# Retiming the next group's decay units, the previous group's MLP and the turn of the routing weights in the pipelined group loop

A Trainium2 kernel in raw Bass, reviewed for correctness before it was run.

## The reference

~~~python
import numpy as np
import jax
import jax.numpy as jnp
def _softmax(x, axis=-1):
    return jax.nn.softmax(x, axis=axis)
def _gelu(x):
    return jax.nn.gelu(x, approximate=True)
def _silu(x):
    return jax.nn.silu(x)
def _sigmoid(x):
    return jax.nn.sigmoid(x)
def _layernorm(x, axis=-1, eps=1e-05):
    m = jnp.mean(x, axis=axis, keepdims=True)
    v = jnp.var(x, axis=axis, keepdims=True)
    return (x - m) / jnp.sqrt(v + eps)
def _scatter_add(tgt, idx, src, axis=0):
    return tgt.at[idx].add(src)
def _segment_sum(src, seg, n):
    return jax.ops.segment_sum(src, seg, n)
kernel_name = 'mk_xattn_ffn_d2_seqx_r8_e5055e'
def setup_inputs(seed: int=0):
    np.random.seed(seed)
    _w = jnp.asarray
    def _rec_inputs():
        import jax
        import jax.numpy as jnp
        _rk = jax.random.key(seed)
        x = -0.0005207 + 1.001 * jax.random.normal(jax.random.fold_in(_rk, 1), (32, 128, 128), jnp.float32)
        _lenS = 128 - jax.random.randint(jax.random.fold_in(_rk, 7), (32,), 0, max(1, 128 // 4) + 1, jnp.int32)
        _lenS2 = 128 - jax.random.randint(jax.random.fold_in(_rk, 8), (32,), 0, max(1, 128 // 4) + 1, jnp.int32)
        _ctx_1024P = jax.random.normal(jax.random.fold_in(_rk, 11), (32, 16, 128), jnp.float32)
        _ctx_1024c = jax.random.dirichlet(jax.random.fold_in(_rk, 511), 0.3 * jnp.ones((16,), jnp.float32), (32, 128))
        _ctx_1024t = jnp.einsum('bsk,bkd->bsd', _ctx_1024c, _ctx_1024P)
        _ctx_1024t = _ctx_1024t * jax.lax.rsqrt(jnp.mean(jnp.square(_ctx_1024t)) + 1e-12) * 0.953939
        ctx_1024 = -0.000514642 + 1.00011 * (_ctx_1024t + 0.3 * jax.random.normal(jax.random.fold_in(_rk, 611), (32, 128, 128), jnp.float32))
        return (x, ctx_1024)
    x, ctx_1024 = _rec_inputs()
    def _L0_xattn_setup():
        import jax, jax.numpy as jnp
        import numpy as np
        DIM = 128
        HEADS = 8
        HEAD_DIM = DIM // HEADS
        TAU = HEAD_DIM ** 0.5
        BS, SEQ = (1, 256)
        key = jax.random.key(seed)
        kq, kk, kv, kb = jax.random.split(key, 4)
        q = jax.random.normal(kq, (BS, SEQ, DIM), jnp.float32)
        k = jax.random.normal(kk, (BS, SEQ, DIM), jnp.float32)
        v = jax.random.normal(kv, (BS, SEQ, DIM), jnp.float32)
        Wi_w = jnp.zeros((HEADS, 3 * DIM), jnp.float32)
        Wi_b = 0.1 * jax.random.normal(kb, (HEADS,), jnp.float32)
        Wf_w = jnp.zeros((HEADS, 3 * DIM), jnp.float32)
        Wf_b = jnp.linspace(3.0, 6.0, HEADS, dtype=jnp.float32)
        gn_w = jnp.ones((DIM,), jnp.float32)
        gn_b = jnp.zeros((DIM,), jnp.float32)
        return {'q': q, 'k': k, 'v': v, 'Wi_w': Wi_w, 'Wi_b': Wi_b, 'Wf_w': Wf_w, 'Wf_b': Wf_b, 'gn_w': gn_w, 'gn_b': gn_b}
    _L0_xattn_all = _L0_xattn_setup()
    _L0_xattn_in = {k: v for k, v in _L0_xattn_all.items() if k in ('Wi_w', 'Wi_b', 'Wf_w', 'Wf_b', 'gn_w', 'gn_b')}
    del _L0_xattn_all
    def _L0_ffn_setup():
        import jax, jax.numpy as jnp
        import numpy as np
        NUM_EXPERTS = 8
        TOP_K = 2
        D_MODEL = 128
        D_FF = 512
        B, S = (2, 256)
        key = jax.random.key(seed)
        k1, k2, k3, k4 = jax.random.split(key, 4)
        scale_in = 1.0 / np.sqrt(D_MODEL)
        scale_ff = 1.0 / np.sqrt(D_FF)
        return {'hidden_states': jax.random.normal(k1, (B, S, D_MODEL), dtype=jnp.float32), 'gate_w': jax.random.normal(k2, (D_MODEL, NUM_EXPERTS), dtype=jnp.float32) * scale_in, 'w1': jax.random.normal(k3, (NUM_EXPERTS, D_MODEL, D_FF), dtype=jnp.float32) * scale_in, 'w2': jax.random.normal(k4, (NUM_EXPERTS, D_FF, D_MODEL), dtype=jnp.float32) * scale_ff}
    _L0_ffn_all = _L0_ffn_setup()
    _L0_ffn_in = {k: v for k, v in _L0_ffn_all.items() if k in ('gate_w', 'w1', 'w2')}
    del _L0_ffn_all
    def _L1_xattn_setup():
        import jax, jax.numpy as jnp
        import numpy as np
        HIDDEN = 128
        HEADS = 16
        HEAD_DIM = 64
        key = jax.random.key(seed)
        ks = jax.random.split(key, 7)
        B, Q, K = (2, 256, 512)
        s = 1.0 / np.sqrt(HIDDEN)
        return {'query': jax.random.normal(ks[0], (B, Q, HIDDEN), dtype=jnp.float32), 'key': jax.random.normal(ks[1], (B, K, HIDDEN), dtype=jnp.float32), 'value': jax.random.normal(ks[2], (B, K, HIDDEN), dtype=jnp.float32), 'w_q': jax.random.normal(ks[3], (HIDDEN, HEADS * HEAD_DIM), dtype=jnp.float32) * s, 'w_k': jax.random.normal(ks[4], (HIDDEN, HEADS * HEAD_DIM), dtype=jnp.float32) * s, 'w_v': jax.random.normal(ks[5], (HIDDEN, HEADS * HEAD_DIM), dtype=jnp.float32) * s, 'w_o': jax.random.normal(ks[6], (HEADS * HEAD_DIM, HIDDEN), dtype=jnp.float32) * s}
    _L1_xattn_all = _L1_xattn_setup()
    _L1_xattn_in = {k: v for k, v in _L1_xattn_all.items() if k in ('w_q', 'w_k', 'w_v', 'w_o')}
    del _L1_xattn_all
    def _L1_ffn_setup():
        import jax, jax.numpy as jnp
        import numpy as np
        D_MODEL = 128
        M = 64
        INNER = 16
        key = jax.random.key(seed)
        ks = jax.random.split(key, 9)
        def init(k, shape, fan_in):
            bound = 1.0 / np.sqrt(fan_in)
            return jax.random.uniform(k, shape, jnp.float32, -bound, bound)
        x = jax.random.normal(ks[0], (16, 512, D_MODEL), dtype=jnp.float32)
        Win = init(ks[1], (D_MODEL, M), D_MODEL)
        bin_ = init(ks[2], (M,), D_MODEL)
        W1 = init(ks[3], (M, INNER), 1)
        b1 = init(ks[4], (M, INNER), 1)
        W2 = init(ks[5], (M, INNER), INNER)
        b2 = init(ks[6], (M,), INNER)
        Wout = init(ks[7], (M, D_MODEL), M)
        bout = init(ks[8], (D_MODEL,), M)
        return {'x': x, 'Win': Win, 'bin_': bin_, 'W1': W1, 'b1': b1, 'W2': W2, 'b2': b2, 'Wout': Wout, 'bout': bout}
    _L1_ffn_all = _L1_ffn_setup()
    _L1_ffn_in = {k: v for k, v in _L1_ffn_all.items() if k in ('Win', 'bin_', 'W1', 'b1', 'W2', 'b2', 'Wout', 'bout')}
    del _L1_ffn_all
    return {'x': x, 'ctx_1024': ctx_1024, 'L0_xattn_Wi_w': _L0_xattn_in['Wi_w'], 'L0_xattn_Wi_b': _L0_xattn_in['Wi_b'], 'L0_xattn_Wf_w': _L0_xattn_in['Wf_w'], 'L0_xattn_Wf_b': _L0_xattn_in['Wf_b'], 'L0_xattn_gn_w': _L0_xattn_in['gn_w'], 'L0_xattn_gn_b': _L0_xattn_in['gn_b'], 'L0_ffn_gate_w': _L0_ffn_in['gate_w'], 'L0_ffn_w1': _L0_ffn_in['w1'], 'L0_ffn_w2': _L0_ffn_in['w2'], 'L1_xattn_w_q': _L1_xattn_in['w_q'], 'L1_xattn_w_k': _L1_xattn_in['w_k'], 'L1_xattn_w_v': _L1_xattn_in['w_v'], 'L1_xattn_w_o': _L1_xattn_in['w_o'], 'L1_ffn_Win': _L1_ffn_in['Win'], 'L1_ffn_bin_': _L1_ffn_in['bin_'], 'L1_ffn_W1': _L1_ffn_in['W1'], 'L1_ffn_b1': _L1_ffn_in['b1'], 'L1_ffn_W2': _L1_ffn_in['W2'], 'L1_ffn_b2': _L1_ffn_in['b2'], 'L1_ffn_Wout': _L1_ffn_in['Wout'], 'L1_ffn_bout': _L1_ffn_in['bout']}
def reference(x, ctx_1024, L0_xattn_Wi_w, L0_xattn_Wi_b, L0_xattn_Wf_w, L0_xattn_Wf_b, L0_xattn_gn_w, L0_xattn_gn_b, L0_ffn_gate_w, L0_ffn_w1, L0_ffn_w2, L1_xattn_w_q, L1_xattn_w_k, L1_xattn_w_v, L1_xattn_w_o, L1_ffn_Win, L1_ffn_bin_, L1_ffn_W1, L1_ffn_b1, L1_ffn_W2, L1_ffn_b2, L1_ffn_Wout, L1_ffn_bout):
    import jax
    import jax.numpy as jnp
    def _L0_xattn_ref(q, k, v, Wi_w, Wi_b, Wf_w, Wf_b, gn_w, gn_b):
        import jax, jax.numpy as jnp
        import numpy as np
        DIM = 128
        HEADS = 8
        HEAD_DIM = DIM // HEADS
        TAU = HEAD_DIM ** 0.5
        BS, SEQ = (1, 256)
        bs, seq, dim = q.shape
        gate_in = jnp.concatenate([q, k, v], axis=-1)
        itilde = jnp.einsum('bsd,hd->bhs', gate_in, Wi_w) + Wi_b[None, :, None]
        ftilde = jnp.einsum('bsd,hd->bhs', gate_in, Wf_w) + Wf_b[None, :, None]
        csum = jnp.cumsum(jax.nn.log_sigmoid(ftilde), axis=-1)
        Fmat = csum[..., :, None] - csum[..., None, :]
        mask = jnp.tril(jnp.ones((seq, seq), dtype=bool))
        F_act = jnp.where(mask, Fmat, -jnp.inf)
        Dtilde = F_act + itilde[..., None, :]
        max_d = jnp.max(Dtilde, axis=-1, keepdims=True)
        D = jnp.exp(Dtilde - max_d)
        qh = q.reshape(bs, seq, HEADS, HEAD_DIM).transpose(0, 2, 1, 3)
        kh = k.reshape(bs, seq, HEADS, HEAD_DIM).transpose(0, 2, 1, 3)
        vh = v.reshape(bs, seq, HEADS, HEAD_DIM).transpose(0, 2, 1, 3)
        Ctilde = jnp.einsum('bhid,bhjd->bhij', qh, kh) * D / TAU
        maxit = jnp.maximum(jnp.abs(jnp.sum(Ctilde, axis=-1, keepdims=True)), jnp.exp(-max_d))
        Htilde = jnp.einsum('bhij,bhjd->bhid', Ctilde, vh) / (maxit + 1e-06)
        x = Htilde.transpose(0, 2, 1, 3).reshape(bs * seq, HEADS, HEAD_DIM)
        mean = jnp.mean(x, axis=-1, keepdims=True)
        var = jnp.var(x, axis=-1, keepdims=True)
        xn = (x - mean) / jnp.sqrt(var + 1e-05)
        out = xn.reshape(bs * seq, DIM) * gn_w + gn_b
        return out.reshape(bs, seq, DIM)
    def _L0_ffn_ref(hidden_states, gate_w, w1, w2):
        import jax, jax.numpy as jnp
        import numpy as np
        NUM_EXPERTS = 8
        TOP_K = 2
        D_MODEL = 128
        D_FF = 512
        B, S = (2, 256)
        b, s, d = hidden_states.shape
        x = hidden_states.reshape(-1, d)
        gate_logits = x @ gate_w
        top_vals, top_idx = jax.lax.top_k(gate_logits, TOP_K)
        top_w = jax.nn.softmax(top_vals.astype(jnp.float32), axis=1).astype(x.dtype)
        combine = jnp.einsum('tke,tk->te', jax.nn.one_hot(top_idx, NUM_EXPERTS, dtype=x.dtype), top_w)
        h = jax.nn.relu(jnp.einsum('td,edf->etf', x, w1))
        expert_out = jnp.einsum('etf,efd->etd', h, w2)
        final = jnp.einsum('etd,te->td', expert_out, combine)
        return final.reshape(b, s, d)
    def _L1_xattn_ref(query, key, value, w_q, w_k, w_v, w_o):
        import jax, jax.numpy as jnp
        import numpy as np
        HIDDEN = 128
        HEADS = 16
        HEAD_DIM = 64
        B, Q, _ = query.shape
        Kl = key.shape[1]
        scale = HEAD_DIM ** (-0.5)
        q = (query @ w_q).reshape(B, Q, HEADS, HEAD_DIM).transpose(0, 2, 1, 3)
        k = (key @ w_k).reshape(B, Kl, HEADS, HEAD_DIM).transpose(0, 2, 1, 3)
        v = (value @ w_v).reshape(B, Kl, HEADS, HEAD_DIM).transpose(0, 2, 1, 3)
        scores = jnp.einsum('bhqd,bhkd->bhqk', q, k) * scale
        attn = jax.nn.softmax(scores, axis=-1)
        out = jnp.einsum('bhqk,bhkd->bhqd', attn, v)
        out = out.transpose(0, 2, 1, 3).reshape(B, Q, HEADS * HEAD_DIM)
        return out @ w_o
    def _L1_ffn_ref(x, Win, bin_, W1, b1, W2, b2, Wout, bout):
        import jax, jax.numpy as jnp
        import numpy as np
        D_MODEL = 128
        M = 64
        INNER = 16
        s = jnp.einsum('btd,dm->btm', x, Win) + bin_
        h = jax.nn.relu(s[..., None] * W1 + b1)
        g = jnp.einsum('btmh,mh->btm', h, W2) + b2
        out = jnp.einsum('btm,md->btd', g, Wout) + bout
        return out
    x = x + _L0_xattn_ref(_layernorm(x, axis=-1), ctx_1024, ctx_1024, L0_xattn_Wi_w, L0_xattn_Wi_b, L0_xattn_Wf_w, L0_xattn_Wf_b, L0_xattn_gn_w, L0_xattn_gn_b)
    x = x + _L0_ffn_ref(_layernorm(x, axis=-1), L0_ffn_gate_w, L0_ffn_w1, L0_ffn_w2)
    x = x + _L1_xattn_ref(_layernorm(x, axis=-1), ctx_1024, ctx_1024, L1_xattn_w_q, L1_xattn_w_k, L1_xattn_w_v, L1_xattn_w_o)
    x = x + _L1_ffn_ref(_layernorm(x, axis=-1), L1_ffn_Win, L1_ffn_bin_, L1_ffn_W1, L1_ffn_b1, L1_ffn_W2, L1_ffn_b2, L1_ffn_Wout, L1_ffn_bout)
    return x
_drawn_inputs = setup_inputs
def setup_inputs(seed=0):
    import zlib
    import numpy as np
    out = dict(_drawn_inputs(seed))
    spreads = {'L0_xattn_Wi_w': (0.0, 0.1),
     'L0_xattn_Wf_w': (0.0, 0.1),
     'L0_xattn_gn_w': (1.0, 0.2),
     'L0_xattn_gn_b': (0.0, 0.1)}
    factors = {'L0_xattn_Wi_b': 64.0, 'L1_ffn_bin_': 23.641}
    for name, (base, spread) in spreads.items():
        noise = np.random.default_rng([zlib.crc32(name.encode()), seed]).standard_normal(out[name].shape)
        drawn = base * np.exp(spread * noise) if base else spread * noise
        out[name] = jnp.asarray(drawn.astype(out[name].dtype))
    for name, factor in factors.items():
        out[name] = (out[name] * factor).astype(out[name].dtype)
    return out
~~~

## The kernel before

This version passed the check below.

Parts that the change does not touch are left out, as marked.

~~~python
from contextlib import ExitStack
import concourse.bass as bass
from concourse import mybir
F32 = mybir.dt.float32
F32R = mybir.dt.float32r
BF16 = mybir.dt.bfloat16
U32 = mybir.dt.uint32
ALU = mybir.AluOpType
ACT = mybir.ActivationFunctionType
AX = mybir.AxisListType.X
P = 128
G = 4
T = G * P
H0, D0 = 8, 16
E0, F0 = 8, 512
FC = F0 // P
NU = E0 * FC
H1, D1 = 16, 64
HQ = 4
NK = (H1 // HQ) * G
MI = 8
ROW2 = 32
BIG = 1e30
UNIT_AT = [16, 18, 20, 22, 24, 26]
LAG = 3
HS_AT = {21: 0, 25: 1, 31: 2}
MLP_AT = 8
EPS = 1e-5
class Group:
    def __init__(self, base, off=0):
        self.base, self.off = base, off
    def count(self, per, n):
        return self.base * per + (self.off * per + n)
    def known(self):
        return isinstance(self.base, int)
    def shift(self, d):
        return Group(self.base, self.off + d)
class Signal:
    def __init__(self, sem, per):
        self.sem, self.per = sem, per
    def at(self, g, n=None):
        v = g.count(self.per, self.per if n is None else n)
        return max(v, 0) if isinstance(v, int) else v
class Chain:
    def __init__(self, signal, eng):
        self.s, self.eng = signal, eng
    def begin(self, g):
        self.g, self.n = g, 0
    def link(self, ins):
        self.n += 1
        ins.then_inc(self.s.sem, 1)
        self.eng.wait_ge(self.s.sem, self.s.at(self.g, self.n))
    def end(self):
        assert self.n == self.s.per, (self.n, self.s.per)
def build(nc, x, ctx_in, Wi_w, Wi_b, Wf_w, Wf_b, gn_w, gn_b, gate_w, w1, w2, w_q, w_k, w_v, w_o,
          Win, bin_, W1, b1, W2, b2, Wout, bout, out):
    NG = x.shape[0] // G
    x_g = x.rearrange("(g b) s d -> g s b d", b=G)
    c_g = ctx_in.rearrange("(g b) s d -> g s b d", b=G)
    out_g = out.rearrange("(g b) s d -> g s b d", b=G)
    with ExitStack() as es:
        def sb(name, shape, dt=F32):
            return es.enter_context(nc.sbuf_tensor(name, shape, dt))
        def sig(name, per):
            return Signal(es.enter_context(nc.semaphore(name)), per)
        bank = [es.enter_context(nc.psum_tensor(f"bank{i}", [P, T], F32)) for i in range(8)]
        UP = bank[0:3]
        YB = bank[3:5]
        TB = bank[5]
        XB = bank[6]
        HB = bank[7]
        PTB = [XB, UP[2]]
        KB = [[UP[1], UP[0], UP[2], UP[0]]] + [[UP[1], UP[0], TB, UP[2]]] * 3
        ident = sb("ident", [P, P])
        ident_bf = sb("ident_bf", [P, P], BF16)
        causal = sb("causal", [P, P], BF16)
        sel = sb("sel", [ROW2 * 2, 8, P], F32R)
        headmask = sb("headmask", [P, H0])
        expert_no = sb("expert_no", [P, G, E0])
        neg_half, eps_col = sb("neg_half", [P, 32]), sb("eps_col", [P, 32])
        spare = sb("spare", [1, 1])
        keep = sb("keep", [H0, T])
        drop = sb("drop", [H0, T])
        wg = sb("wg", [ROW2 * 2, 3 * P])
        wgx = sb("wgx", [P, ROW2 * 2])
        wgc = sb("wgc", [P, ROW2 * 2])
        gbias = sb("gbias", [ROW2 * 2, 1])
        gnw = sb("gnw", [P, P])
        gnb = sb("gnb", [P, P])
        wgate = sb("wgate", [P, E0])
        w1h, w1l = sb("w1h", [P, E0, F0], F32R), sb("w1l", [P, E0, F0], F32R)
        w2h, w2l = sb("w2h", [P, NU, P], F32R), sb("w2l", [P, NU, P], F32R)
        wqk_h, wqk_l = sb("wqk_h", [P, H1, P], F32R), sb("wqk_l", [P, H1, P], F32R)
        wvo_h, wvo_l = sb("wvo_h", [P, H1, P], F32R), sb("wvo_l", [P, H1, P], F32R)
        f_inh, f_inl = sb("f_inh", [P, MI * P], F32R), sb("f_inl", [P, MI * P], F32R)
        f_bias = sb("f_bias", [P, MI])
        f_out = sb("f_out", [P, MI, P])
        f_last = sb("f_last", [P, P])
        x0, c0 = sb("x0", [P, G, P]), sb("c0", [P, G, P])
        xh = sb("xh", [P, G, P])
        xhT, cT = sb("xhT", [P, G, P]), sb("cT", [P, G, P])
        caug = sb("caug", [P, G, H0, D0 + 1])
        irow, frow = sb("irow", [H0, T]), sb("frow", [H0, T])
        trow = sb("trow", [H0, T])
        acat = sb("acat", [P, T])
        mhl = sb("mhl", [ROW2 * 2, G, P], F32R)
        acol, emd = sb("acol", [P, G, H0]), sb("emd", [P, G, H0])
        work = sb("work", [P, 5632])
        qm = work[:, 0:2048].rearrange("p (n h i) -> p n h i", n=2, h=H0)
        ex = work[:, 2048:3072].rearrange("p (n h i) -> p n h i", n=2, h=4)
        pr = work[:, 3072:4608].rearrange("p (n h i) -> p n h i", n=3, h=HQ)
        pts = work[:, 4608:5632].rearrange("p (n h i) -> p n h i", n=2, h=HQ)
        hs = sb("hs", [P, G * H0, D0 + 1])
        hn = work[:, 512:1024].rearrange("p (r d) -> p r d", d=D0)
        hq = work[:, 2048:2560].rearrange("p (r d) -> p r d", d=D0)
        sm = sb("sm", [P, 8, 32])
        stats = [sm[:, 6:8, :].rearrange("p a r -> p (a r)")[:, 6 * G * i:6 * G * i + 6 * G].rearrange("p (b s) -> p b s", s=6)
                 for i in range(2)]
        mv = [sb(f"mv{i}", [P, G, 2]) for i in range(4)]
        rstd = [sb(f"rstd{i}", [P, 32 if i == 4 else G]) for i in range(5)]
        x1, x2, x3 = sb("x1", [P, G, P]), sb("x2", [P, G, P]), sb("x3", [P, G, P])
        xh2T = work[:, 0:512].rearrange("p (b d) -> p b d", b=G)
        x2h, x2l = sb("x2h", [P, T], F32R), sb("x2l", [P, T], F32R)
        logit = sb("logit", [P, G, E0])
        top = sb("top", [P, G, 8])
        topi = sb("topi", [P, G, 8], U32)
        topf = sb("topf", [P, G, 2])
        pe12 = sb("pe12", [P, 4, G])
        comb = sb("comb", [P, 3, G, E0])
        chl = sb("chl", [ROW2 * 2, T], F32R)
        cb = sb("cb", [P, 2, T])
        yacc = sb("yacc", [P, G, P])
        ytmp = sb("ytmp", [P, 2, T])
        uh = sb("uh", [P, HQ, T], F32R)
        ul = sb("ul", [P, HQ, T], F32R)
        cA = sb("cA", [P, G, P])
        cTh, cTl = sb("cTh", [P, G, P], F32R), sb("cTl", [P, G, P], F32R)
        xg = sb("xg", [P, G, P])
        x3h, x3l = sb("x3h", [P, G, P], F32R), sb("x3l", [P, G, P], F32R)
        vv = [cb[:, 0, :], cb[:, 1, :], ytmp[:, 0, :], ytmp[:, 1, :]]
        pm = sb("pm", [P, 3, 3, HQ])
        xh4h, xh4l = (t[:, :, :].rearrange("p b d -> p (b d)") for t in (x3h, x3l))
        fh = work[:, 4608:5632].rearrange("p (n t) -> p n t", n=2)
        res = sb("res", [P, G, P])
        x3b = res
        gate_in = es.enter_context(nc.semaphore("gate_in"))
        affine_in = es.enter_context(nc.semaphore("affine_in"))
        set_pool = es.enter_context(nc.semaphore("set_pool"))
        blank = es.enter_context(nc.semaphore("blank"))
        stage_in = [es.enter_context(nc.semaphore(f"stage_in{i}")) for i in range(6)]
        stage_hi = es.enter_context(nc.semaphore("stage_hi"))
        stage_lo = es.enter_context(nc.semaphore("stage_lo"))
        qk_in = es.enter_context(nc.semaphore("qk_in"))
        vo_in = es.enter_context(nc.semaphore("vo_in"))
        dve_first = es.enter_context(nc.semaphore("dve_first"))
        gates_folded = es.enter_context(nc.semaphore("gates_folded"))
        fold_in = es.enter_context(nc.semaphore("fold_in"))
        set_pe = es.enter_context(nc.semaphore("set_pe"))
        set_act = es.enter_context(nc.semaphore("set_act"))
        set_dve = es.enter_context(nc.semaphore("set_dve"))
        ffn_in = es.enter_context(nc.semaphore("ffn_in"))
        ffn_fold = es.enter_context(nc.semaphore("ffn_fold"))
        ffn_pe = es.enter_context(nc.semaphore("ffn_pe"))
        zeroed = es.enter_context(nc.semaphore("zeroed"))
        x_in, c_in, ca_in = sig("x_in", 16), sig("c_in", 16), sig("ca_in", 16)
        stored = sig("stored", 16)
        ln_var = [sig(f"ln_var{i}", 1) for i in range(5)]
        ln_rstd = [sig(f"ln_rstd{i}", 4 if i == 4 else 1) for i in range(5)]
        dve_ln = [sig(f"dve_ln{i}", 1) for i in range(4)]
        pool_ln = [sig(f"pool_ln{i}", 1) for i in range(5)]
        xh1_ready, xh1_turned, xhT_ready = sig("xh1_ready", 1), sig("xh1_turned", 1), sig("xhT_ready", 1)
        c_turned, cT_ready, caug_ready = sig("c_turned", 1), sig("cT_ready", 1), sig("caug_ready", 1)
        gates_done, gates_read = sig("gates_done", 1), sig("gates_read", 1)
        act_gates, softplus_ready = sig("act_gates", 3), sig("softplus_ready", 1)
        dve_rows = sig("dve_rows", 6)
        acat_ready, acat_turned, acol_ready = sig("acat_ready", 1), sig("acat_turned", 1), sig("acol_ready", 1)
        qm_ready = sig("qm_ready", G)
        d_done, e_added, e_exp = sig("d_done", 2 * G), sig("e_added", 2 * G), sig("e_exp", 2 * G)
        s_done, c_done, h_done = sig("s_done", 2 * G), sig("c_done", 2 * G), sig("h_done", 2 * G)
        hs_ready, dve_gn = sig("hs_ready", G), sig("dve_gn", 9)
        hn_scaled, pool_gn = sig("hn_scaled", 1), sig("pool_gn", 2)
        x1_ready = sig("x1_ready", 1)
        xh2_ready, xh2_turned, xh2T_ready = sig("xh2_ready", 1), sig("xh2_turned", 1), sig("xh2T_ready", 1)
        x2hl_ready, dve_split = sig("x2hl_ready", 1), sig("dve_split", 1)
        logits_done, logits_read = sig("logits_done", 1), sig("logits_read", 1)
        dve_top, top_diff, top_exp = sig("dve_top", 9), sig("top_diff", 1), sig("top_exp", 1)
        comb_ready, comb_turned, chl_ready = sig("comb_ready", 1), sig("comb_turned", 1), sig("chl_ready", 1)
        dve_chl = sig("dve_chl", 1)
        cb_done, cb_ready = sig("cb_done", E0), sig("cb_ready", E0)
        up_done, hh_ready, hl_ready = sig("up_done", NU), sig("hh_ready", NU), sig("hl_ready", NU)
        down_done, ymul = sig("down_done", NU), sig("ymul", E0)
        yadd, y_turned, x2_ready = sig("yadd", E0 - 1), sig("y_turned", 1), sig("x2_ready", 1)
        ca_turned, cth_ready, ctl_ready = sig("ca_turned", 1), sig("cth_ready", 1), sig("ctl_ready", 1)
        xh3_ready, xh3_turned = sig("xh3_ready", 1), sig("xh3_turned", 1)
        x3h_ready, x3l_ready = sig("x3h_ready", 1), sig("x3l_ready", 1)
        u_done, uh_ready, ul_ready = sig("u_done", H1), sig("uh_ready", H1), sig("ul_ready", H1)
        v_done, v_ready = sig("v_done", NK), sig("v_ready", NK)
        a_done, a_max, p_exp = sig("a_done", NK), sig("a_max", NK), sig("p_exp", NK)
        r_ready, p_ready = sig("r_ready", NK), sig("p_ready", NK)
        pt_done, pts_ready, pv_done = sig("pt_done", NK), sig("pts_ready", NK), sig("pv_done", NK)
        x3_ready, x3b_ready = sig("x3_ready", 1), sig("x3b_ready", 1)
        xh4_ready, xh4_turned, xh4h_ready = sig("xh4_ready", 1), sig("xh4_turned", 1), sig("xh4h_ready", 1)
        xh4l_ready = sig("xh4l_ready", 1)
        fu_done, fh_ready, fd_done = sig("fu_done", MI), sig("fh_ready", MI), sig("fd_done", MI)
        res_ready = sig("res_ready", 1)
        selw = ytmp[0:ROW2 * 2, :, :].rearrange("p a (h i) -> p (a h) i", i=P)
        w1row = x1[:, :, :].rearrange("p b d -> p (b d)"), x2[:, :, :].rearrange("p b d -> p (b d)")
        yrow = yacc[:, :, :].rearrange("p b d -> p (b d)")
        win_s, wout_s, b2_rep = yrow[:, 0:64], yrow[0:64, 64:192], yrow[0:64, 192:320]
        bout_row, b2_col = yrow[:, 320:448], yrow[0:64, 448:449]
        bin_c, w1_c, b1_c, w2_c = (logit[:, i, :] for i in range(4))
        wT = work[:, 2048:4096]
        proj_s = [work[:, 0:1024], work[:, 1024:2048], cb[:, :, :].rearrange("p n t -> p (n t)")]
        wo_s = [x3, xg]
        stage = [work[:, 4096:4608], work[:, 4608:5120], work[:, 5120:5632], ytmp[:, 0, :], ytmp[:, 1, :],
                 res[:, :, :].rearrange("p b d -> p (b d)")]
        JB = [YB[0], YB[1], UP[2], HB]
        n_turned = lambda w, half: (2, 4, 10)[w] + half
        n_joined = lambda w, q: (0, 6, 12)[w] + q
        n_low = lambda w, q: 4 * (w - 1) + q + 1
        def joined(t, q):
            return t[:, :, :].rearrange("p (i two) d -> p two i d", two=2)[:, q % 2, 4 * (q // 2):4 * (q // 2) + 4]
# ... lines 223 to 302 left out
        def _(pool):
# ... lines 304 to 382 left out
            def attention(g, more):
                n = g.shift(1)
                rsqrt(2, g, mv[2][:, :, 1])
                for k in range(NK):
                    pool.wait_ge(r_ready.sem, r_ready.at(g, k + 1))
                    gp.tensor_tensor(pr[:, k % 3], pr[:, k % 3],
# ... lines 389 to 419 left out
        def _(act):
# ... lines 421 to 493 left out
            def experts(g, more, prev):
                n, p = g.shift(1), g.shift(-1)
                for u in range(NU):
# ... lines 497 to 506 left out
                    if prev:
                        if u == 7:
                            tokens4(p)
                        if MLP_AT <= u < MLP_AT + MI:
                            mlp_inner(p, u - MLP_AT)
                    if more:
                        if u == 8:
# ... lines 514 to 520 left out
                        elif u == 15:
                            columns(n)
                        if u - 1 in UNIT_AT:
                            decayed(n, UNIT_AT.index(u - 1))
                        if u == 31:
                            decayed(n, 6)
                        if u in HS_AT:
                            head_outputs(n, HS_AT[u])
                    if u == 30:
                        act.wait_ge(ca_turned.sem, ca_turned.at(g))
                        sc.activation(flat(cTh), TB[:, :], ACT.Copy).then_inc(cth_ready.sem, 1)
            def attention(g, more):
# ... lines 533 to 561 left out
                sc.activation(flat(x3h), TB[:, :], ACT.Copy).then_inc(x3h_ready.sem, 1)
                for k in range(NK + LAG):
                    next_q = k % HQ == HQ - 1 and k < NK - 1
                    if k >= LAG:
                        turned(k - LAG)
                    if next_q:
                        for h in range(k + 1, k + 1 + HQ):
                            key_side(h)
                    if k < NK:
                        exponentials(k)
                    if more:
# ... lines 573 to 578 left out
                        elif k == 13:
                            top_weight(n)
                        elif k == NK + 1:
                            inner_high(n, 0)
            def body(g, more, prev):
# ... lines 584 to 625 left out
        def _(dve):
# ... lines 627 to 715 left out
            def head_norm(g, part):
                R = G * H0
# ... lines 718 to 812 left out
            def experts(g, more, prev):
# ... lines 814 to 827 left out
                for u in range(NU):
# ... lines 829 to 833 left out
                    if prev:
# ... lines 835 to 840 left out
                        elif u == 7:
                            tokens4(p)
                        elif u == MLP_AT + MI + 1:
                            result(p)
                    if more:
# ... lines 846 to 849 left out
                        elif 12 <= u <= 14:
                            gate_rows(n, u - 12)
                        if u - 1 in UNIT_AT:
                            weigh(n, UNIT_AT.index(u - 1))
                        if u in UNIT_AT:
                            decay(n, UNIT_AT.index(u))
                    if more and u == 30:
                        decay(n, 6)
# ... lines 858 to 864 left out
            def attention(g, more):
# ... lines 866 to 901 left out
                v.tensor_tensor(flat(x3l), TB[:, :], flat(x3h), ALU.subtract).then_inc(x3l_ready.sem, 1)
                for k in range(NK + 1):
                    next_q = k % HQ == HQ - 1 and k < NK - 1
                    if k < NK:
                        row_max(k)
                    if k >= 1:
                        row_scale(k - 1)
                    if next_q:
                        for h in range(k + 1, k + 1 + HQ):
                            key_side(h)
                    if 2 <= k + 1 < NK:
                        values(k + 1)
                    if more:
# ... lines 915 to 990 left out
        def _(pe):
# ... lines 992 to 1073 left out
            def logits(g):
# ... lines 1075 to 1077 left out
                last.then_inc(logits_done.sem, 1)
            def turn_choice(g):
                pe.wait_ge(logits_read.sem, logits_read.at(g))
                pe.wait_ge(comb_ready.sem, comb_ready.at(g))
                for b in range(G):
                    last = pe.transpose(TB[0:E0, P * b:P * b + P], comb[:, 2, b, :], ident[:])
                last.then_inc(comb_turned.sem, 1)
            def inner(g, c, bank=XB, alone=True):
                if c == 0:
                    pe.wait_ge(xh4l_ready.sem, xh4l_ready.at(g))
                elif alone:
                    pe.wait_ge(fh_ready.sem, fh_ready.at(g, c))
                cols = slice(P * c, P * c + P)
                split(bank[:, :], f_inh[:, cols], f_inl[:, cols], xh4h, xh4l, True, True).then_inc(fu_done.sem, 1)
            def outer(g, c):
                pe.wait_ge(fh_ready.sem, fh_ready.at(g, c + 1))
                for b in range(G):
                    last = pe.matmul(HB[:, P * b:P * b + P], fh[:, c % 2, P * b:P * b + P], f_out[:, c, :],
                                     start=(c == 0 and b == 0), stop=(c == MI - 1), skip_group_check=True)
                last.then_inc(fd_done.sem, 1)
            def up(g, u):
                e, c = u // FC, u % FC
                if u >= 3:
                    pe.wait_ge(hl_ready.sem, hl_ready.at(g, u - 2))
                cols = slice(P * c, P * c + P)
                split(UP[u % 3][:, :], w1h[:, e, cols], w1l[:, e, cols], x2h[:], x2l[:],
                      True, True).then_inc(up_done.sem, 1)
            def experts(g, more, prev):
                n, p = g.shift(1), g.shift(-1)
                def spread(e):
                    if e == 0:
                        pe.wait_ge(chl_ready.sem, chl_ready.at(g))
                    else:
                        pe.wait_ge(cb_ready.sem, cb_ready.at(g, e))
                    if more and e == 2:
                        pe.wait_ge(xhT_ready.sem, xhT_ready.at(n))
                    elif more and e == 3:
                        pe.wait_ge(gates_read.sem, gates_read.at(n))
                        pe.wait_ge(act_gates.sem, act_gates.at(n, 1))
                    elif more and e == 4:
                        pe.wait_ge(acol_ready.sem, acol_ready.at(n))
                    pe.matmul(TB[:, :], sel[:, e, :], chl[:, :], start=True, stop=True).then_inc(cb_done.sem, 1)
                def down(u):
                    e, c = u // FC, u % FC
                    pe.wait_ge(hl_ready.sem, hl_ready.at(g, u + 1))
                    if c == 0 and e >= 2:
                        pe.wait_ge(ymul.sem, ymul.at(g, e - 1))
                    split(YB[e % 2][:, :], w2h[:, u, :], w2l[:, u, :], uh[:, u % 4, :], ul[:, u % 4, :],
                          c == 0, c == FC - 1).then_inc(down_done.sem, 1)
                for u in range(NU + 3):
                    if 3 <= u < NU:
                        up(g, u)
                    if u < NU and u % FC == 1:
                        spread(u // FC)
                    if u >= 3:
                        down(u - 3)
                    if prev:
                        if u == 7:
                            pe.wait_ge(xh4_ready.sem, xh4_ready.at(p))
                            pe.wait_ge(cb_ready.sem, cb_ready.at(g, 2))
                            turn(xg, xh4_turned)
                        if MLP_AT <= u < MLP_AT + MI:
                            inner(p, u - MLP_AT)
                        if MLP_AT < u <= MLP_AT + MI:
                            outer(p, u - MLP_AT - 1)
                    if more:
                        if u == 8:
                            pe.wait_ge(xh1_ready.sem, xh1_ready.at(n))
                            if prev:
                                pe.wait_ge(xh4l_ready.sem, xh4l_ready.at(p))
                            else:
                                pe.wait_ge(cb_ready.sem, cb_ready.at(g, 2))
                            turn(xh, xh1_turned)
                        elif u == 9:
                            pe.wait_ge(c_in.sem, c_in.at(n))
                            pe.wait_ge(cb_ready.sem, cb_ready.at(g, 3))
                            turn(c0, c_turned)
                        elif u == 10:
                            gates(n)
                        elif u == 15:
                            pe.wait_ge(cb_ready.sem, cb_ready.at(g, 4))
                            turn_rows(n)
                        if u in UNIT_AT:
                            k = UNIT_AT.index(u)
                            if k == 0 and prev:
                                pe.wait_ge(fh_ready.sem, fh_ready.at(p))
                            decay_after(n, k)
                            if k == 1 and prev:
                                pe.wait_ge(res_ready.sem, res_ready.at(p))
                            if k:
                                outputs(n, k - 1)
                        if u - 1 in UNIT_AT:
                            scores_after(n, UNIT_AT.index(u - 1))
                    if more and u == 30:
                        decay_after(n, 6)
                        outputs(n, 5)
                    if u == 30:
                        pe.wait_ge(ca_in.sem, ca_in.at(g))
                        pe.wait_ge(cb_ready.sem, cb_ready.at(g, E0))
                        turn(cA, ca_turned)
            def attention(g, more, prev):
                n = g.shift(1)
                def key_side(h):
                    if h == 0:
                        pe.wait_ge(ctl_ready.sem, ctl_ready.at(g))
                        pe.wait_ge(hl_ready.sem, hl_ready.at(g))
                    elif h == HQ - 1:
                        pe.wait_ge(ul_ready.sem, ul_ready.at(g, 2))
                    elif h >= HQ and h % HQ == 0:
                        pe.wait_ge(v_ready.sem, v_ready.at(g, h))
                    elif h >= HQ and h % HQ == HQ - 1:
                        pe.wait_ge(pts_ready.sem, pts_ready.at(g, h - 2 * HQ + 1))
                    split(KB[h // HQ][h % HQ][:, :], wqk_h[:, h, :], wqk_l[:, h, :], flat(cTh), flat(cTl),
                          True, True).then_inc(u_done.sem, 1)
                def scores(k):
                    q, b = k // G, k % G
                    if k == 0:
                        pe.wait_ge(x3l_ready.sem, x3l_ready.at(g))
                    if b == 0:
                        pe.wait_ge(ul_ready.sem, ul_ready.at(g, HQ * (q + 1)))
                    if k == 1:
                        pe.wait_ge(ymul.sem, ymul.at(g))
                    if k >= 2:
                        pe.wait_ge(p_exp.sem, p_exp.at(g, k - 1))
                    cols = slice(P * b, P * b + P)
                    split(YB[k % 2][:, :].rearrange("p (h j) -> p h j", h=HQ), x3h[:, b, :], x3l[:, b, :],
                          uh[:, :, cols], ul[:, :, cols], True, True).then_inc(a_done.sem, 1)
                def values(k):
                    q, b = k // G, k % G
                    if k:
                        pe.wait_ge(v_ready.sem, v_ready.at(g, k))
                    if k == 0:
                        pe.wait_ge(ul_ready.sem, ul_ready.at(g, 1))
                    elif k % HQ == 0:
                        pe.wait_ge(ul_ready.sem, ul_ready.at(g, k + 1))
                    cols = slice(HQ * q, HQ * q + HQ)
                    split(UP[1][:, :].rearrange("p (h j) -> p h j", h=HQ), cTh[:, b, :], cTl[:, b, :],
                          wvo_h[:, cols, :], wvo_l[:, cols, :], True, True).then_inc(v_done.sem, 1)
                def turn_probs(k):
                    pe.wait_ge(p_ready.sem, p_ready.at(g, k + 1))
                    if k >= 2:
                        pe.wait_ge(pts_ready.sem, pts_ready.at(g, k - 1))
                    if k % HQ == 1:
                        pe.wait_ge(ul_ready.sem, ul_ready.at(g, min(HQ * (k // HQ + 2), H1)))
                    for i in range(HQ):
                        last = pe.transpose(PTB[k % 2][:, P * i:P * i + P], pr[:, k % 3, i, :], ident[:])
                    last.then_inc(pt_done.sem, 1)
                def weighted(k):
                    q, b = k // G, k % G
                    if k == 0 and more:
                        pe.wait_ge(hs_ready.sem, hs_ready.at(n))
                    elif k == 0 and prev:
                        pe.wait_ge(res_ready.sem, res_ready.at(g.shift(-1)))
                    pe.wait_ge(pts_ready.sem, pts_ready.at(g, k + 1))
                    pe.wait_ge(v_ready.sem, v_ready.at(g, k + 1))
                    for i in range(HQ):
                        last = pe.matmul(HB[:, P * b:P * b + P], pts[:, k % 2, i, :], vv[k % 4][:, P * i:P * i + P],
                                         start=(k == 0 and i == 0), stop=(q == 3 and i == HQ - 1),
                                         skip_group_check=True)
                    last.then_inc(pv_done.sem, 1)
                key_side(0)
                key_side(1)
                if more:
                    scores_after(n, 6)
                pe.wait_ge(yadd.sem, yadd.at(g))
                turn(yacc, y_turned)
                key_side(2)
                if more:
                    decay_after(n, 7)
                key_side(3)
                values(0)
                if more:
                    outputs(n, 6)
                    scores_after(n, 7)
                values(1)
                pe.wait_ge(x2_ready.sem, x2_ready.at(g))
                pe.wait_ge(xh3_ready.sem, xh3_ready.at(g))
                turn(xg, xh3_turned)
                if more:
                    outputs(n, 7)
                for k in range(NK + LAG):
                    next_q = k % HQ == HQ - 1 and k < NK - 1
                    if LAG <= k < NK + LAG - 1:
                        turn_probs(k - LAG)
                    if k < NK:
                        scores(k)
                    if next_q:
                        for h in range(k + 1, k + 1 + HQ):
                            key_side(h)
                    if 2 <= k + 1 < NK:
                        values(k + 1)
                    if more:
                        if k == NK:
                            pe.wait_ge(x2hl_ready.sem, x2hl_ready.at(n))
                            up(n, 0)
                        elif k == NK + 1:
                            pe.wait_ge(v_ready.sem, v_ready.at(g))
                            up(n, 1)
                        elif k == 15:
                            turn_choice(n)
                    if k == NK + LAG - 2:
                        turn_probs(NK - 1)
                    if k >= LAG:
                        weighted(k - LAG)
                    if more:
                        if k == 11:
                            pe.wait_ge(ul_ready.sem, ul_ready.at(g))
                            pe.wait_ge(xh2_ready.sem, xh2_ready.at(n))
                            turn(xh, xh2_turned)
                        elif k == 12:
                            logits(n)
                        elif k == NK + 2:
                            up(n, 2)
            def body(g, more, prev):
                experts(g, more, prev)
                attention(g, more, prev)
            def prologue():
                g = Group(0)
                turn_gates()
                for w in range(2):
                    for half in range(2):
                        turn_weights(w, half)
                pe.wait_ge(set_act, 1)
                pe.wait_ge(xh1_ready.sem, xh1_ready.at(g))
                turn(xh, xh1_turned)
                join(1, 0)
                join(1, 1)
                pe.wait_ge(c_in.sem, c_in.at(g))
                pe.wait_ge(xhT_ready.sem, xhT_ready.at(g))
                turn(c0, c_turned)
                join(1, 2)
                gates(g)
                join(1, 3)
                for half in range(2):
                    turn_weights(2, half)
                for q in range(4):
                    join(2, q)
                pe.wait_ge(gates_read.sem, gates_read.at(g))
                pe.wait_ge(act_gates.sem, act_gates.at(g, 1))
                turn_rows(g)
                pe.wait_ge(set_dve, n_low(2, 3))
                for k in range(2 * G + 1):
                    if k < 2 * G:
                        if k >= 2:
                            pe.wait_ge(e_added.sem, e_added.at(g, k - 1))
                        decay(g, k, (XB, YB[0])[k % 2])
                        if k >= 2:
                            pe.wait_ge(c_done.sem, c_done.at(g, k - 1))
                        scores0(g, k, (UP[0], UP[1])[k % 2])
                    if k >= 1:
                        outputs(g, k - 1)
                pe.wait_ge(ffn_fold, 1)
                pe.matmul(UP[2][:, 0:P], b2_rep, wout_s, start=True, stop=True).then_inc(ffn_pe, 1)
                pe.wait_ge(xh2_ready.sem, xh2_ready.at(g))
                turn(xh, xh2_turned)
                logits(g)
                pe.wait_ge(x2hl_ready.sem, x2hl_ready.at(g))
                for u in range(3):
                    up(g, u)
                turn_choice(g)
            def epilogue(g):
                pe.wait_ge(xh4_ready.sem, xh4_ready.at(g))
                turn(xg, xh4_turned)
                for c in range(MI + 1):
                    if c < MI:
                        if c >= 2:
                            pe.wait_ge(fh_ready.sem, fh_ready.at(g, c - 1))
                        inner(g, c, (XB, UP[0])[c % 2], alone=False)
                    if c >= 1:
                        outer(g, c - 1)
            run(body, prologue, epilogue, pe)
_INS = ['x', 'ctx_1024', 'L0_xattn_Wi_w', 'L0_xattn_Wi_b', 'L0_xattn_Wf_w', 'L0_xattn_Wf_b', 'L0_xattn_gn_w',
        'L0_xattn_gn_b', 'L0_ffn_gate_w', 'L0_ffn_w1', 'L0_ffn_w2', 'L1_xattn_w_q', 'L1_xattn_w_k',
        'L1_xattn_w_v', 'L1_xattn_w_o', 'L1_ffn_Win', 'L1_ffn_bin_', 'L1_ffn_W1', 'L1_ffn_b1', 'L1_ffn_W2',
        'L1_ffn_b2', 'L1_ffn_Wout', 'L1_ffn_bout']
def kernel(**inputs):
    import numpy as _np
    import concourse.bacc as _bacc
    from concourse import mybir as _mybir
    from concourse.bass_utils import run_bass_kernel_spmd as _run
    nc = _bacc.Bacc("TRN2", target_bir_lowering=False, num_devices=1, dynamic_dma_scratch_size=256)
    arrays, args = {}, []
    for name in _INS:
        a = _np.ascontiguousarray(inputs[name])
        arrays[f"in_{name}_dram"] = a
        args.append(nc.dram_tensor(f"in_{name}_dram", a.shape, _mybir.dt.from_np(a.dtype), kind="ExternalInput").ap())
    shape = arrays["in_x_dram"].shape
    args.append(nc.dram_tensor("out_0_dram", shape, _mybir.dt.float32, kind="ExternalOutput").ap())
    build(nc, *args)
    r = _run(nc, [arrays], core_ids=[0])
    return r.results[0]["out_0_dram"]
~~~

## The change

The kernel overlaps three groups: while group g runs its experts, the previous group's MLP and the next group's decayed attention fill the gaps. The change starts the MLP (`MLP_AT`) and the decay units (`UNIT_AT`) one expert step later, and moves the first two head-output copies (`HS_AT`) along with them. It also moves `turn_choice(n)` on PE from attention step 15 to the end of step 16, so that PE does not stall there on the routing weights. No arithmetic changes.

~~~diff
--- before.py
+++ after.py
@@ -20,12 +20,12 @@
 NK = (H1 // HQ) * G
 MI = 8
 ROW2 = 32
 BIG = 1e30
-UNIT_AT = [16, 18, 20, 22, 24, 26]
+UNIT_AT = [17, 19, 21, 23, 25, 27]
 LAG = 3
-HS_AT = {21: 0, 25: 1, 31: 2}
-MLP_AT = 8
+HS_AT = {22: 0, 26: 1, 31: 2}
+MLP_AT = 9
 EPS = 1e-5
 class Group:
     def __init__(self, base, off=0):
         self.base, self.off = base, off
@@ -1272,10 +1272,8 @@
                             up(n, 0)
                         elif k == NK + 1:
                             pe.wait_ge(v_ready.sem, v_ready.at(g))
                             up(n, 1)
-                        elif k == 15:
-                            turn_choice(n)
                     if k == NK + LAG - 2:
                         turn_probs(NK - 1)
                     if k >= LAG:
                         weighted(k - LAG)
@@ -1285,8 +1283,10 @@
                             pe.wait_ge(xh2_ready.sem, xh2_ready.at(n))
                             turn(xh, xh2_turned)
                         elif k == 12:
                             logits(n)
+                        elif k == NK:
+                            turn_choice(n)
                         elif k == NK + 2:
                             up(n, 2)
             def body(g, more, prev):
                 experts(g, more, prev)
~~~

## The check

The check is the build for the chip, then a run in the instruction-level simulator with its race detector on. The run must end, and the outputs must be finite and agree with the reference within bounds. The ways it can end:

A. it passes
B. a data race: two accesses to the same memory (SBUF, PSUM or DRAM) that nothing orders, a PSUM bank conflict among them
C. a semaphore race: a wait that different increments can meet, or an increment or clear that is not ordered with a wait and can change what the wait sees
D. deadlock or hang: instructions wait on each other for ever, whether the build finds the cycle, the simulator stops, or the run times out
E. NaN or inf turns up in an output or on the way
F. wrong values: finite, but they differ from the reference by more than the check allows
G. a read of memory that was never written or still holds another tile's data, or an access out of bounds
H. the build refuses the kernel: no space, an operand or instruction that the hardware rules do not allow, or a check of the builder such as low-precision accumulation
I. the chip stops the program with an error

## The review, before the run

Only program order changes. In the moved work no wait takes its count from `u`. The main risk is therefore a cyclic wait, followed by an ordering that held only through the old order.

**MLP on XB and HB.** `inner` now runs at u=9..16 and `outer` at u=10..17.
- `inner(c)` waits `fh_ready.at(g, c)`, which ACT raises at step 8+c. `outer(c)` at u=10+c waits `fh_ready` c+1, from ACT step 9+c. Both look backwards.
- At u=8, `turn(xh)` now precedes `inner(p, 0)`. It waits `xh4l_ready` itself, so nothing was borrowed from `inner`.
- At u=9, `spread(2)` waits `xhT_ready` ahead of `inner(p, 0)`. If ACT made `xhT` at step 9 after `mlp_inner`, this would cycle. The old order had the same shape with `inner(p, 1)` and passed.
- ACT now runs `columns(n)` (u=15) before `mlp_inner(7)` (u=16). The PE counterparts, `turn_rows` at 15 and `inner(7)` at 16, swap the same way.

**XB handover to the units.** At u=17 `outer(p, 7)` is emitted, then `fh_ready.at(p)` is awaited, then `decay_after(n, 0)`. All eight MLP reads of XB are finished by then.

**HB handover.** DVE's `result(p)` moves to MLP_AT+MI+1 = 18. PE waits `res_ready` at k=1, u=19, before `outputs(n, 0)`. `result(p)` there needs `fd_done` from PE 17.

**Unit pipeline.**

| Work | Steps |
|---|---|
| PE and DVE decay | 17, 19, …, 27 |
| scores, `decayed`, `weigh` | 18, 20, …, 28 |
| `outputs(0..4)` | 19, …, 27 |
| `outputs(5)` | 30 |

- Unit 6 stays at u=30, two steps after `weigh(5)`. All steps stay below NU=32, so no call is dropped on ACT or DVE.
- Head copy 0 at 22 follows `outputs(1)` at 21. Copy 1 at 26 follows `outputs(3)` at 25. Copy 2 at 31 follows `outputs(5)` at 30.

**Parity against the spreads.** `spread` still falls at 17, 21, 25, 29, the first three now in the same step as a decay rather than a score. If scores used TB, `spread(5)` at 21 would precede `outputs(1)`'s wait. The old schedule would then have left `spread(7)` at 29 with no visible wait after the scores at 27. The attention phase also puts `turn(yacc)` into TB between unit 6's scores and their consumer. Scores therefore appear to share XB with decay, and TB is untouched by the shift.

**Expert loop.** `down(4e)` at u=4e+3 waits `ymul` e-1, several DVE steps back. The two `ytmp` slots leave Pool slack of about one expert if it waits on the later scores before writing `qm` again.

**`turn_choice`.** It writes TB after `logits_read` and `comb_ready`. The next TB write is `spread(0)`, which waits `chl_ready`.
- `comb_ready` could be met at the earlier point, so it can be met later.
- PE now does `weighted(12)`, `turn_probs(13)`, `up(n, 0)` and `weighted(13)` first. None of these may depend on `comb_turned`.
- `weighted(13)` needs ACT's `turned(13)` at step 16, behind `exponentials(15)` and so behind DVE's `row_max(15)`. A DVE wait on `comb_turned` at k≤14 would cycle; at k=15 or 16 it follows `row_max(15)`.
- `top_weight` on ACT is at k=13, which makes a k≤14 wait unlikely.
- `up(n, 0)` needs `x2hl_ready` before the turn. The prologue already uses that order: `up` 0..2, then `turn_choice`.
- The visible ACT chain has nothing between k=13 and NK+1 that could wait on the turn.

**Other items.** Increments per group are unchanged, so no semaphore count shifts. Shapes, dtypes, `start` flags and initialisation are untouched. `fh` (work 4608:5632) does not overlap `ex` (2048:3072).

Least trusted place: the unseen DVE step that reads the turned choice from TB, relative to `row_max(15)` and the x2 split.

A 86%, B 4%, C 1%, D 7%, E 0.5%, F 1%, G 0.3%, H 0.1%, I 0.1%.

Forecast: A

## The result

The version failed with a data race.

~~~text
PsumBankConflict: PSUM bank conflict (core 0): Activation READ(bank5) and the earlier PE WRITE(bank5) both use PSUM bank 5, partitions 0-31, and nothing orders them: the earlier instruction is PE instruction #4710 and engine Activation is only synchronized with PE instructions through #4700. Two engines may not access one 2048-byte PSUM bank within the same 32-partition quadrant at the same time, reads included and whether or not their bytes overlap (here partitions 0-127 on PE and 0-127 on Activation): the bank is one single-ported RAM per partition and the hardware does not arbitrate. On trn2 the NEFF runs to completion and NRT reports TRAINIUM_NC_ERROR_TYPE_PSUM_COLLISION (NRT_EXEC_COMPLETED_WITH_ERR, code 1004), a colliding read can return corrupted data and a colliding Activation or DVE write is mostly dropped; measured for every pairing of a PE write, an Activation read or write and a DVE read or write in one block, clean across quadrants and across banks. Order the two with a semaphore wait, or put them on different banks. (neuron-cc's scheduler fences such pairs, in a pass concourse does not run; Tile serializes the accesses to each PSUM bank.)
Prior Instruction I-5857 :  PE Matmult wait:S[cb_ready]>=58 out=[dt.float32@bank5_set:[[512, 128], [1, 512]]] in=[dt.float32r@chl_set:[[512, 64], [1, 512]], dt.float32r@sel_set+256:[[1024, 64], [1, 128]]] start_tensor_calc=True stop_tensor_calc=True tile_size=(64, 128) tile_position=(0, 0)  update:S[cb_done]++1
Current Instruction I-1575 : ACT Activation wait:S[xh4_turned]>=7 out=[dt.float32r@x3h_set:[[512, 128], [1, 512]]] in=[dt.float32@bank5_set:[[512, 128], [1, 512]], 0, 1, 0] func=ActivationFunctionType.Copy  update:S[xh4h_ready]++1
~~~

## The repair

A later version passed the same check. Against the failing version:

~~~diff
--- before.py
+++ after.py
@@ -1103,18 +1103,20 @@
                 split(UP[u % 3][:, :], w1h[:, e, cols], w1l[:, e, cols], x2h[:], x2l[:],
                       True, True).then_inc(up_done.sem, 1)
             def experts(g, more, prev):
                 n, p = g.shift(1), g.shift(-1)
                 def spread(e):
                     if e == 0:
                         pe.wait_ge(chl_ready.sem, chl_ready.at(g))
                     else:
                         pe.wait_ge(cb_ready.sem, cb_ready.at(g, e))
+                    if prev and not more and e == 2:
+                        pe.wait_ge(xh4l_ready.sem, xh4l_ready.at(p))
                     if more and e == 2:
                         pe.wait_ge(xhT_ready.sem, xhT_ready.at(n))
                     elif more and e == 3:
                         pe.wait_ge(gates_read.sem, gates_read.at(n))
                         pe.wait_ge(act_gates.sem, act_gates.at(n, 1))
                     elif more and e == 4:
                         pe.wait_ge(acol_ready.sem, acol_ready.at(n))
                     pe.matmul(TB[:, :], sel[:, e, :], chl[:, :], start=True, stop=True).then_inc(cb_done.sem, 1)
                 def down(u):
@@ -1267,31 +1269,31 @@
                     if 2 <= k + 1 < NK:
                         values(k + 1)
                     if more:
                         if k == NK:
                             pe.wait_ge(x2hl_ready.sem, x2hl_ready.at(n))
                             up(n, 0)
                         elif k == NK + 1:
                             pe.wait_ge(v_ready.sem, v_ready.at(g))
                             up(n, 1)
+                        elif k == 15:
+                            turn_choice(n)
                     if k == NK + LAG - 2:
                         turn_probs(NK - 1)
                     if k >= LAG:
                         weighted(k - LAG)
                     if more:
                         if k == 11:
                             pe.wait_ge(ul_ready.sem, ul_ready.at(g))
                             pe.wait_ge(xh2_ready.sem, xh2_ready.at(n))
                             turn(xh, xh2_turned)
                         elif k == 12:
                             logits(n)
-                        elif k == NK:
-                            turn_choice(n)
                         elif k == NK + 2:
                             up(n, 2)
             def body(g, more, prev):
                 experts(g, more, prev)
                 attention(g, more, prev)
             def prologue():
                 g = Group(0)
                 turn_gates()
                 for w in range(2):
~~~

## Which parts matter

Each of these was run through the same check:

- only the part of the repair at lines 1112 to 1112 (from `if more and e == 2:`) of the failing version: passed the check
- only the part of the repair at lines 1276 to 1276 (from `if k == NK + LAG - 2:`) of the failing version: failed with a data race ("PsumBankConflict: PSUM bank conflict (core 0): PE WRITE(bank5) and the earlier DVE READ(bank5) both use PSUM bank 5, partitions 0-31, and nothing orders them: the earlier instruction is DVE instruction #350 and engine PE is only synchronized with DVE instructions through #347. Two engines may not access one 2048-byte PSUM bank within the same 32-partition quadrant at the same time, reads included and whether or not their bytes overlap (here partitions 0-7 on DVE and 0-7 on PE): the bank is one single-ported RAM per partition and the hardware does not arb")
- only the part of the repair at lines 1287 to 1288 (from `elif k == NK:`) of the failing version: deadlocked ("DeadlockException: Deadlock detected! / simulate(): machine quiescent with 9 timeline(s) still parked — deadlock: /   core 0 I-1023: parked on SemWait { wait: SyncWait { sync_type: semaphore, id: 187, ant_name: Some("cb_done"), wait_mode: sem_ge_reg, wait_value: None, wait_reg: Some("Activation_tmp_1020") }, receive_overhead_ns: 4 }")

## Why

The fault lies in the last group, where one wait carried an ordering for a bank that its own instruction does not write. TB is `bank[5]`. At `u == 7`, PE turns the previous group's normalised tokens into it with `turn(xg, xh4_turned)`, and ACT and DVE then run `tokens4(p)`. The ACT copy in the message reads bank 5 after `xh4_turned`. The next PE write of TB comes from `spread(2)`, because `u % FC == 1` puts it at u = 9.

Before the change, `MLP_AT` was 8. PE emitted `inner(p, 0)` at u = 8, and for chunk 0 it begins with `pe.wait_ge(xh4l_ready.sem, xh4l_ready.at(g))`. PE therefore could not reach `spread(2)` until the tokens had been taken out of TB. With `MLP_AT = 9`, both calls fall in step 9, and `spread(u // FC)` stands above the `if prev:` block. The bank is now overwritten before the wait.

When `more` is true, another wait covers this. At `u == 8`, PE waits for `xh4l_ready.at(p)` ahead of `turn(xh, xh1_turned)`. That wait sits under `if more:`. With `more` false and `prev` true it vanishes, and so does the `xhT_ready` wait inside `spread`. All that is left in `spread(2)` is `cb_ready.at(g, 2)`, which PE had already awaited at u = 7, before the turn. The `hl_ready` waits in `up(8)`, `down(5)` and `up(9)` ask for counts 6, 6 and 7 of this group, which DVE raises in its steps 5 and 6, before `tokens4(p)` at step 7.

The numbers agree:
- There are 32 / 4 = 8 groups, and `cb_ready` counts 8 per group. The wait of 58 is 7·8 + 2, so it is `spread(2)` of group 7, the last.
- `xh4_turned>=7` is the turn for group 6, which is `p`.
- ACT is synchronised with PE through #4700, and the conflicting write is #4710. In code order, `up(8)`, `down(5)` and `up(9)` stand between the turn and `spread(2)`. Nine instructions fit if `split` issues three each; its body is not shown.

The repair's cure is the added pair in `spread`: `if prev and not more and e == 2:` with the wait on `xh4l_ready.at(p)`. The run with that part alone passed. It restores a real order, the same wait that `inner` and the `u == 8` branch use, so it does not merely quiet the checker. That `xh4l_ready` also covers ACT's read is inferred from the matching `x3h`/`x3l` code in `attention`, since `tokens4` is left out.

Moving `turn_choice(n)` back has nothing to do with the fault. The version with only the added wait keeps it at `k == NK` and passes. The other two partial runs fail because each takes half of the move:
- Adding the call at `k == 15` while keeping the later one turns the choice twice in each `attention` that has a next group. The reported conflict, PE writing partitions 0-7 of bank 5 against a DVE read, fits the second `turn_choice` writing `TB[0:E0, ...]`. The printed message names no source line.
- Removing the call at `k == NK` without the other leaves no `turn_choice(n)` in `attention`. In code order that call came first; in the next group's `experts`, PE's `spread(0)` follows and waits on `chl_ready`, and its matmul increments `cb_done`. Nine timelines are parked; the one wait that the message prints is on `cb_done`, with a register named for ACT. That `chl` depends on `comb_turned` is inferred, because its producer is not shown.

The repair keeps the new `UNIT_AT`, `HS_AT` and `MLP_AT`, so the shift itself passes this check once the order is restored. Setting only `MLP_AT` back to 8 was not run. No run shows what the output values would have been.

## On a chip

It can do harm on a chip. By the Trainium skill's "PSUM — Partial Sum Buffer", a TensorE write meeting a ScalarE read on one bank and quadrant ends the run with status 1004 and mostly wrong read data. By the code, `spread(2)` with `start=True` overwrites all of TB, so even a late read without a collision would copy the spread weights instead of group 6's tokens; whether the timing on a chip brings either about is not shown.

## The review in hindsight

The review went wrong at "It waits `xh4l_ready` itself, so nothing was borrowed from `inner`." That assumed a trip with `more` true. The printed wait is nested under `if more:` and then `if u == 8:`, so the last group never executes it. The next bullet asks about a cycle; the `xhT_ready` wait it names is likewise guarded, by `if more and e == 2:`, so it gives the last group no order either.

Walking PE from u = 7 to 9 with `prev` true and `more` false would have shown it: `turn(xg, ...)` into TB, then `up(8)`, `down(5)`, `up(9)`, then `spread(2)` into TB, whose own wait is only an already satisfied `cb_ready`, and `inner(p, 0)` after that. The parity check looked at spreads from u = 17 on and concluded "TB is untouched by the shift", although `spread(2)` at u = 9 now shared its step with the moved MLP. The least trusted place, the DVE read of the turned choice, did no harm in the run with only the added wait; B was given 4%.

## What to carry to other kernels

When a step moves in a hand-scheduled pipeline, list every wait it carries and ask which later writes on that engine relied on it, including writes to banks the step itself does not touch. Then trace each combination of the flags that guard the body, the last trip above all, because a wait that covers the steady state may sit under a flag that is false there. Two calls on one engine that land in the same step are issued in their textual order, so compare that order with the old one. On a semaphore that only counts up, a count already awaited earlier on the same engine orders nothing that was started after that wait.
